# A change to a kernel

A Trainium2 kernel in raw Bass. Each change is traced through the code before it is run; then its result is given, and at the end why.

## The inputs

From the reference program:

~~~python
kernel_name = 'mk_recurrent_d2_jaxref_r8_718d5f'
~~~

The reference program's inputs, by name, type and shape:

~~~text
L0_attn_hidden_states: float32 [1, 1024, 256]
L0_attn_Wq: float32 [256, 2048]
L0_attn_bq: float32 [2048]
L0_attn_Wc: float32 [256, 1]
L0_attn_bc: float32 [1]
L0_attn_Wk: float32 [256, 128]
L0_attn_bk: float32 [128]
L0_attn_Wv: float32 [256, 128]
L0_attn_bv: float32 [128]
L0_attn_Wlk: float32 [256, 2048]
L0_attn_blk: float32 [2048]
L0_attn_Wlv: float32 [256, 2048]
L0_attn_blv: float32 [2048]
L0_attn_qn_w: float32 [128]
L0_attn_kn_w: float32 [128]
L0_attn_sink_k: float32 [16, 128]
L0_attn_sink_v: float32 [16, 128]
L0_attn_Wo: float32 [2048, 256]
L0_attn_bo: float32 [256]
L0_ffn_router_w: float32 [32, 256]
L0_ffn_gate_w: float32 [32, 96, 256]
L0_ffn_up_w: float32 [32, 96, 256]
L0_ffn_down_w: float32 [32, 256, 96]
L1_attn_Wq: float32 [2048, 256]
L1_attn_bq: float32 [2048]
L1_attn_Wk: float32 [512, 256]
L1_attn_bk: float32 [512]
L1_attn_Wv: float32 [512, 256]
L1_attn_bv: float32 [512]
L1_attn_Wo: float32 [256, 2048]
L1_attn_bo: float32 [256]
L1_attn_key_weights: float32 [32]
L1_ffn_weight: float32 [256, 256]
L1_ffn_lora_A: float32 [8, 16, 256]
L1_ffn_lora_B: float32 [8, 256, 16]
L1_ffn_router_w: float32 [8, 256]
~~~

## The kernel

This version passes the check below. Parts that the changes do not touch are left out, as marked.

~~~python
import numpy as np
import concourse.bass as bass
from concourse import mybir
from contextlib import ExitStack
F32 = mybir.dt.float32
BF16 = mybir.dt.bfloat16
FR = mybir.dt.float32r
I32 = mybir.dt.int32
U16 = mybir.dt.uint16
ALU = mybir.AluOpType
ACT = mybir.ActivationFunctionType
AX = mybir.AxisListType.X
P = 128
S = 1024
T = S // P
# ... lines 16 to 27 left out
G1, HPG, HD1 = 8, 4, 64
# ... lines 29 to 32 left out
def ge(eng, sem, value):
    if not isinstance(value, int) or value > 0:
        eng.wait_ge(sem, value)
class Link:
    def __init__(self, eng, sem, base=0):
        self.eng, self.sem, self.count, self.base = eng, sem, 0, base
# ... lines 39 to 57 left out
def build(nc, din, dout):
    with ExitStack() as ctx:
# ... lines 60 to 62 left out
        def sem(name):
            return ctx.enter_context(nc.semaphore(name))
# ... lines 65 to 70 left out
        ID = sb("ID", [P, P])
# ... lines 72 to 105 left out
        PS = ctx.enter_context(nc.psum_tensor("PS", [P, 8, 512], F32))
# ... lines 107 to 111 left out
        def load(sp, dst, src):
            sp.dma_start(dst, src).then_inc(consts, 16)
            loads["n"] = loads.get("n", 0) + 1
        def layer_norm(tag, XN, with_loads):
# ... lines 116 to 120 left out
            with nc.Block() as block:
                if with_loads:
                    @block.sync
                    def _(sp):
                        sp.dma_start(X[:], din["x"].rearrange("(t p) d -> p t d", p=P)).then_inc(x_loaded, 16)
                        sp.dma_start(ID[:], din["ident"]).then_inc(x_loaded, 16)
# ... lines 127 to 149 left out
                def _(dve):
# ... lines 151 to 161 left out
                    for t in range(T):
                        nc.vector.tensor_scalar(XN[:, t, :], X[:, t, :], MV[:, t, 0:1], SC[:, 1, t:t + 1],
                                                ALU.subtract, ALU.mult).then_inc(xn_ready, 1)
# ... lines 165 to 174 left out
                def _(act):
                    for t in range(T):
                        act.wait_ge(turned, t + 1)
                        nc.scalar.activation(XNT[:, :, t * P:(t + 1) * P],
                                             PS[:, t % 4, 0:D].rearrange("p (k n) -> p k n", k=KT),
                                             ACT.Copy).then_inc(copied, 1)
        def route(tag, LG, e0, E, K, compress):
# ... lines 182 to 208 left out
            with nc.Block() as block:
                @block.tensor
                def _(pe):
# ... lines 212 to 223 left out
                    if compress:
# ... lines 225 to 235 left out
                        nc.tensor.transpose(PS[:, 6, 0:C0], CKE[0:C0, 0:HD0], ID[0:C0, 0:C0]).then_inc(c_turn, 1)
# ... lines 237 to 242 left out
                def _(act):
                    if compress:
                        act.wait_ge(c_max, 1)
                        nc.scalar.activation(MROW[0:1, 0:S], MROW[0:1, 0:S], ACT.Exp).then_inc(c_exp, 1)
# ... lines 247 to 249 left out
                    nc.scalar.activation(WT[0:E, :].rearrange("e (j n) -> e j n", j=2), PS[0:E, 1:3, :],
                                         ACT.Copy).then_inc(w_copied, 1)
# ... lines 252 to 265 left out
                def _(dve):
                    v = nc.vector
                    if compress:
# ... lines 269 to 272 left out
                        row = MROW[0:1, 0:S].rearrange("p (c r) -> p c r", r=RB)
# ... lines 274 to 277 left out
                        v.tensor_tensor(row, row, small.unsqueeze(2).to_broadcast([1, C0, RB]),
                                        ALU.subtract).then_inc(c_max, 1)
# ... lines 280 to 290 left out
                    v.tensor_tensor(buf(6), buf(0), each(T8[:, :, 0]), ALU.subtract).then_inc(shifted, 1)
# ... lines 292 to 294 left out
                    src, dst, step = 3, 4, 1
                    while step < E:
# ... lines 297 to 299 left out
                        src, dst, step = dst, src, 2 * step
# ... lines 301 to 342 left out
        MROW = BIG[:, 0:S + P + C0]
# ... lines 344 to 374 left out
        with nc.Block() as block:
            @block.sync
            def _(sp):
                def step(g, p):
                    ge(sp, h_used, UN * (g - 1))
                    sp.dma_start(WG[:, p], din["gate_t"][:, bass.ds(g * QKV, QKV)]
                                 .rearrange("(k p) n -> p k n", p=P)).then_inc(w_loaded[p], 16)
                    sp.dma_start(WU[:, p], din["up_t"][:, bass.ds(g * QKV, QKV)]
                                 .rearrange("(k p) n -> p k n", p=P)).then_inc(w_loaded[p], 16)
                    sp.dma_start(WD[:, p], din["down_t"][bass.ds(g * QKV, QKV), :]
                                 .rearrange("(c p) n -> p c n", p=P)).then_inc(w_loaded[p], 16)
                    for c, a, b, e in pieces:
                        sp.dma_start(WX[a:b, p, c, :],
                                     wt_dram[bass.ds(g * EG + e, 1), :].to_broadcast([b - a, S])
                                     ).then_inc(w_loaded[p], 16)
# ... lines 390 to 404 left out
                def step(g, p):
                    pe.wait_ge(w_loaded[p], (g - p) * (8 * MOE_LOADS) + 16 * MOE_LOADS)
                    for c in range(CH):
                        for n in range(2):
                            v = g * UN + (2 * c + n)
                            s = (2 * c + n) % 2
                            for bank, w, used, done in ((4, WG, g_used, g_done), (5, WU, h_ready, u_done)):
                                ge(pe, used, v - 1)
                                for k in range(KT):
                                    ins = nc.tensor.matmul(PS[:, bank + 2 * s, :], w[:, p, k, c * P:(c + 1) * P],
                                                           XNT[:, k, n * 512:(n + 1) * 512],
                                                           start=(k == 0), stop=(k == KT - 1))
                                ins.then_inc(done, 1)
                            if c or n:
                                q = 2 * c + n - 1
                                down(v - 1, p, q // 2, q % 2, isinstance(g, int) and g == 0 and q < 2)
                            elif not (isinstance(g, int) and g == 0):
                                down(v - 1, 1 - p, CH - 1, 1, False)
# ... lines 423 to 429 left out
            def _(act):
                def step(g):
                    for q in range(UN):
                        v = g * UN + q
                        act.wait_ge(g_done, v + 1)
                        ge(act, h_ready, v - 1)
                        nc.scalar.activation(SG[:, q % 2, :], PS[:, 4 + 2 * (q % 2), :], ACT.Silu).then_inc(g_used, 1)
# ... lines 437 to 444 left out
            def _(dve):
                def step(g, p):
                    dve.wait_ge(w_loaded[p], (g - p) * (8 * MOE_LOADS) + 16 * MOE_LOADS)
                    for q in range(UN):
                        v = g * UN + q
                        c, n = q // 2, q % 2
                        dve.wait_ge(g_used, v + 1)
                        nc.vector.tensor_tensor(SG[:, q % 2, :], SG[:, q % 2, :],
                                                WX[:, p, c, n * 512:(n + 1) * 512], ALU.mult).then_inc(hu_link, 1)
                        dve.wait_ge(hu_link, v + 1)
                        dve.wait_ge(u_done, v + 1)
                        ge(dve, h_used, v - 1)
                        nc.vector.tensor_tensor(HU[:, q % 2, :], SG[:, q % 2, :], PS[:, 5 + 2 * (q % 2), :],
                                                ALU.mult).then_inc(h_ready, 1)
# ... lines 459 to 477 left out
        B_PJ, B_QK, B_S, B_PT, B_CTX = 0, 2, 3, 5, 6
# ... lines 479 to 481 left out
        with nc.Block() as block:
# ... lines 483 to 489 left out
            def _(dve):
# ... lines 491 to 496 left out
                for a in range(2):
                    v.tensor_tensor(C0T[:, :, a * HD0:(a + 1) * HD0], tcos,
                                    wn[:, a:a + 1, :].to_broadcast([P, T, HD0]), ALU.mult)
                    for b in range(2):
                        v.tensor_tensor(S0T[:, :, a * ROPE0 + 32 * b:a * ROPE0 + 32 * b + 32],
                                        tsin[:, :, 32 * b:32 * b + 32],
                                        wn[:, a:a + 1, 32 * (1 - b):32 * (1 - b) + 32].to_broadcast([P, T, 32]),
# ... lines 504 to 506 left out
        def real(h, n):
            return not isinstance(h, int) or 0 <= h < n
        with nc.Block() as block:
            @block.sync
            def _(sp):
                def step(h, p):
                    ge(sp, biased, T * (h - 1))
                    sp.dma_start(WR[:, p], din["w0"][:, bass.ds(h * QKV, QKV)]
                                 .rearrange("(k p) n -> p k n", p=P)).then_inc(wq_loaded[p], 16)
                    sp.dma_start(BR[:, p, :], din["b0"][bass.ds(h, 1), :].to_broadcast([P, QKV])
                                 ).then_inc(wq_loaded[p], 16)
# ... lines 518 to 523 left out
            def _(pe):
                def project(h, p, t):
                    if t == 0:
                        pe.wait_ge(wq_loaded[p], (h - p) * 16 + 32)
                    ge(pe, biased, T * h + t - 1)
                    for k in range(KT):
                        ins = nc.tensor.matmul(PS[:, B_PJ + t % 2, 0:QKV], XNT[:, k, t * P:(t + 1) * P],
                                               WR[:, p, k, :], start=(k == 0), stop=(k == KT - 1))
                    ins.then_inc(projected, 1)
                def turn(h, t):
                    pe.wait_ge(roped, 2 * h + (t // 4 + 1))
                    ge(pe, qkt_ready, T * h + t)
                    for a in range(2):
                        ins = nc.tensor.transpose(PS[:, B_QK, a * P:(a + 1) * P], ROT[:, t, a * P:(a + 1) * P], ID[:])
                    ins.then_inc(turned, 1)
                def scores(h, p, t):
                    b = B_S + t % 2
                    pe.wait_ge(qkt_ready, T * h + t + 1)
                    ge(pe, expd, T * h + t - 1)
# ... lines 543 to 550 left out
                def turn_p(h, t):
                    pe.wait_ge(p_ready, T * h + t + 1)
                    ge(pe, pt_ready, T * h + t)
                    for a in range(0 if t else 1, 2):
                        nc.tensor.transpose(PS[:, B_PT, a * P:(a + 1) * P], PB[:, t % 2, a * P:(a + 1) * P], ID[:])
                    nc.tensor.transpose(PS[0:C0 + 1, B_PT, 2 * P:3 * P], PB[:, t % 2, 2 * P:WIDTH0],
                                        ID[:]).then_inc(p_turned, 1)
                def values(h, p, t):
# ... lines 559 to 561 left out
                    if t % 4 == 0:
                        ge(pe, ctx_copied, 2 * h + t // 4 - 1)
# ... lines 564 to 569 left out
                def step(i, p):
                    for t in range(T):
                        if real(i, H0):
                            project(i, p, t)
                        h, u = lagged(i, t, LAG_TURN)
                        if real(h, H0):
                            turn(h, u)
                        h, u = lagged(i, t, LAG_SCORES)
                        if real(h, H0):
                            scores(h, 1 - p if t >= LAG_SCORES else p, u)
                        h, u = lagged(i, t, LAG_TURN_P)
                        if real(h, H0):
                            turn_p(h, u)
                        h, u = lagged(i, t, LAG_VALUES)
                        if real(h, H0):
                            values(h, 1 - p if t >= LAG_VALUES else p, u)
# ... lines 586 to 593 left out
            def _(dve):
                v = nc.vector
                def bias(h, p, t):
                    if t == 0:
                        dve.wait_ge(wq_loaded[p], (h - p) * 16 + 32)
                    ge(dve, ctx_done, T * (h - 2) + min(t + 2, T))
                    dve.wait_ge(projected, T * h + t + 1)
                    v.tensor_tensor(RAW[:, p, t, :], PS[:, B_PJ + t % 2, 0:QKV], BR[:, p, :],
# ... lines 602 to 613 left out
                def rope(h, p, f):
                    n = 2 * h + f
                    dve.wait_ge(swapped, n + 1)
                    ge(dve, turned, T * (h - 1) + 4 * f + 4)
                    tt = slice(4 * f, 4 * f + 4)
# ... lines 619 to 630 left out
                def normalise(h, t):
                    s, u = t % 2, T * h + t
                    dve.wait_ge(expd, u + 1)
                    v.reciprocal(RS[:, s, :], LS[:, s, :]).then_inc(recip_link, 1)
# ... lines 635 to 641 left out
                def step(i, p):
                    for t in range(T):
                        h, u = lagged(i, t, LAG_SCORES + 1)
                        if real(h, H0):
                            normalise(h, u)
                        if real(i, H0):
                            bias(i, p, t)
                        if t == 0 and real(i - 1, H0):
                            rope(i - 1, 1 - p, 0)
                        if t == 4 and real(i - 1, H0):
                            rope(i - 1, 1 - p, 1)
                        h, u = lagged(i, t, LAG_SCORES)
                        if real(h, H0):
                            maxima(h, u)
                        h, u = lagged(i, t, LAG_VALUES + 1)
                        if u % 4 == 3 and real(h, H0):
                            copy_ctx(h, u // 4)
                        if t == 4 and real(i, H0):
                            square_sums(i, p, 0)
                        if t == 0 and real(i - 1, H0):
                            square_sums(i - 1, 1 - p, 1)
# ... lines 663 to 670 left out
            def _(act):
                def square(h, p, f):
                    n = 2 * h + f
                    act.wait_ge(biased, T * h + 4 * f + 4)
                    ge(act, roped, n)
                    tt = slice(4 * f, 4 * f + 4)
# ... lines 677 to 680 left out
                def copy_qk(h, t):
                    act.wait_ge(turned, T * h + t + 1)
                    nc.scalar.activation(QKT[:, :, t * P:(t + 1) * P],
                                         PS[:, B_QK, 0:256].rearrange("p (a n) -> p a n", a=2),
                                         ACT.Copy).then_inc(qkt_ready, 1)
                def exps(h, t):
                    s, u = t % 2, T * h + t
                    act.wait_ge(maxed, u + 1)
                    ge(act, p_turned, u - 1)
# ... lines 690 to 693 left out
                def copy_pt(h, t):
                    s, u = t % 2, T * h + t
                    act.wait_ge(p_turned, u + 1)
                    ge(act, ctx_done, u - 1)
                    lo = 0 if t else P
                    nc.scalar.activation(PT0[:, s, lo:2 * P], PS[:, B_PT, lo:2 * P], ACT.Copy)
                    nc.scalar.activation(PT0[0:C0 + 1, s, 2 * P:3 * P], PS[0:C0 + 1, B_PT, 2 * P:3 * P],
                                         ACT.Copy).then_inc(pt_ready, 1)
                def step(i, p):
                    for t in range(T):
                        h, u = lagged(i, t, LAG_TURN)
                        if real(h, H0):
                            copy_qk(h, u)
                        h, u = lagged(i, t, LAG_SCORES)
                        if real(h, H0):
                            exps(h, u)
                        h, u = lagged(i, t, LAG_TURN_P)
                        if real(h, H0):
                            copy_pt(h, u)
                        if t == 3 and real(i, H0):
                            square(i, p, 0)
                        if t == 7 and real(i, H0):
                            square(i, p, 1)
# ... lines 717 to 724 left out
            def _(pool):
                g = nc.gpsimd
                def scale(h, p, f):
                    n = 2 * h + f
                    link = Link(pool, nrm_link, n * (RSQRT_TENSOR_STEPS + 1))
                    tt = slice(4 * f, 4 * f + 4)
                    pool.wait_ge(summed, n + 1)
                    r = NRM[:, 2, f, :]
                    rsqrt_tensor_steps(g, link, r, NRM[:, 0, f, :], NRM[:, 1, f, :], NRM[:, 3, f, :], NC)
                    x = RAW[:, p, tt, 0:256].rearrange("p t (a d) -> p a t d", a=2)
                    for a in range(2):
                        ins = g.tensor_tensor(x[:, a], x[:, a], r.rearrange("p (a t) -> p a t", a=2)[:, a, :]
                                              .unsqueeze(2).to_broadcast([P, 4, HD0]), ALU.mult)
                    link(ins)
                    sw = TMP[:].rearrange("p a n -> p (a n)")[:, 0:512].rearrange("p (t a d) -> p t a d", t=4, a=2)
                    for a in range(2):
                        for b in range(2):
                            ins = g.tensor_tensor(sw[:, :, a, 32 * b:32 * b + 32],
                                                  x[:, a, :, 32 * (1 - b):32 * (1 - b) + 32],
                                                  S0T[:, tt, a * ROPE0 + 32 * b:a * ROPE0 + 32 * b + 32], ALU.mult)
                    ins.then_inc(swapped, 1)
                def sinks(h, p):
                    ge(pool, scored, T * (h - 1))
                    g.tensor_copy(CK[:, p, C0:C0 + 1], SKT[:, bass.ds(h, 1)]).then_inc(sink_k_set, 1)
                    pool.wait_ge(sink_k_set, h + 1)
                    ge(pool, ctx_done, T * (h - 1))
                    g.tensor_copy(CV[C0:C0 + 1, p, :], SVR[C0:C0 + 1, bass.ds(h * HD0, HD0)]).then_inc(sink_v_set, 1)
                    pool.wait_ge(sink_v_set, h + 1)
                def step(i, p):
                    if real(i - 1, H0):
                        scale(i - 1, 1 - p, 1)
                    if real(i, H0):
                        sinks(i, p)
                        scale(i, p, 0)
# ... lines 759 to 764 left out
        def output(tag, OT, WO, store):
# ... lines 766 to 768 left out
            with nc.Block() as block:
# ... lines 770 to 777 left out
                def _(pe):
                    for t in range(T):
                        ge(pe, used_o, t - 1)
# ... lines 781 to 806 left out
        W16 = BIG[:, 0:S].rearrange("p (j n) -> p j n", j=2)
        AXW = BIG[:, S:2 * S].rearrange("p (j n) -> p j n", j=2)
        with nc.Block() as block:
            @block.tensor
            def _(pe):
# ... lines 812 to 820 left out
                for t in range(T):
                    ge(pe, f_silu, t - 3)
# ... lines 823 to 828 left out
            def _(act):
                act.wait_ge(f_wide, 1)
                nc.scalar.activation(W16, PS[:, 0:2, :], ACT.Copy).then_inc(f_w, 1)
# ... lines 832 to 835 left out
            def _(dve):
                dve.wait_ge(f_w, 1)
                dve.wait_ge(f_ax, 1)
                for j in range(2):
                    nc.vector.scalar_tensor_tensor(out=AXW[:, j, :], in0=PS[:, 2 + j, :], scalar=SCALING1,
# ... lines 841 to 850 stand in the diff
        BR1 = sb1("BR1", [P, 2, QKV])
        KW = sb1("KW", [P, 2, HPG])
        KC = sb1("KC", [P, HPG])
        T1 = sb1("T1", [P, T, 2 * HD1])
        C1T, S1T = T1[:, :, 0:HD1], T1[:, :, HD1:2 * HD1]
        WO1A = sb1("WO1A", [P, NPAIR // 2, D])
        WO1B = XNT[:].rearrange("p k s -> p (k s)").rearrange("p (h n) -> p h n", n=D)
# ... lines 858 to 868 stand in the diff
        q_turned, q_upper, q_split = sem("q1_turned"), sem("q1_upper"), sem("q1_split")
# ... lines 870 to 876 stand in the diff
        NT = 4
        B_PJ, B_O, B_M, B_ST, B_T = 0, 1, 2, 4, 7
        PIECES = []
        for half in range(2):
            for j in range(NT * (half + 1)):
                first = max(half * 512, j * P)
                PIECES.append((half, j, first, (half + 1) * 512 - first,
                               PIECES[-1][4] + PIECES[-1][3] if PIECES else 0))
        NC1 = len(PIECES)
        M_PIECES = [(t, 0, (t + 1) * P, True) for t in range(NT)]
        for t in range(NT, T):
            M_PIECES += [(t, 512, (t - NT + 1) * P, True), (t, 0, 512, False)]
# ... lines 889 to 895 stand in the diff
        SLOT_Q = (10, 11)
        HEADS_Q, HEADS_M, HEADS_MT = 3, 2, 1
# ... lines 898 to 903 stand in the diff
            @block.sync
            def _(sp):
                sp.dma_start(C1T, din["cos1"].rearrange("(t p) d -> p t d", p=P)).then_inc(t1_loaded, 16)
                sp.dma_start(S1T, din["sin1"].rearrange("(t p) d -> p t d", p=P)).then_inc(t1_loaded, 16)
                def load_weights(g, p):
                    if not isinstance(g, int) or g >= 2:
                        sp.wait_ge(biased, T * (g - 1))
                    sp.dma_start(WR1[:, p], din["w1"][:, bass.ds(g * QKV, QKV)]
                                 .rearrange("(k p) n -> p k n", p=P)).then_inc(w1_loaded[p], 16)
                    sp.dma_start(BR1[:, p, :], din["b1"][bass.ds(g, 1), :].to_broadcast([P, QKV])
                                 ).then_inc(w1_loaded[p], 16)
                    sp.dma_start(KW[:, p, :], din["kw"][bass.ds(g, 1), :].to_broadcast([P, HPG])
                                 ).then_inc(w1_loaded[p], 16)
                def step(i, p):
                    for hh in range(HPG):
                        n = HPG * i + hh
                        if hh == 0 and real(i + 1, G1):
                            load_weights(i + 1, 1 - p)
# ... lines 922 to 929 stand in the diff
                sp.dma_start(WO1A[:], wo1[:, 0:NPAIR // 2, :]).then_inc(wo1_loaded, 16)
                with sp.Fori(1, G1 - 2, 2) as i:
                    step(i, 1)
                    step(i + 1, 0)
# ... lines 934 to 939 stand in the diff
                def scores(n, hh, p, c):
                    half, j, first, w, _at = PIECES[c]
                    bank = PS[:, B_ST + c % 3, 0:w]
                    if c == 0:
# ... lines 944 to 955 stand in the diff
                def maxima(n, hh, p, g, c):
                    t, first, w, last = M_PIECES[c]
                    if c == 0:
                        pe.wait_ge(q_split, 2 * n + 1)
                        if hh == 0:
                            pe.wait_ge(k_split, 2 * g + 2)
                    if c == NT:
                        pe.wait_ge(q_split, 2 * n + 2)
                    ge(pe, m_reduced, NC1 * n + c - 1)
                    bank = PS[:, B_M + c % 2, 0:w]
                    ins = nc.tensor.matmul(bank, QH[0:HD1, hh, t * P:(t + 1) * P],
                                           KH[0:HD1, p, first:first + w], start=True, stop=not last)
                    if last:
                        ins = nc.tensor.matmul(bank[:, w - P:w], IDB[:], MASK1[:], start=False, stop=True)
                    ins.then_inc(m_scored, 1)
                def turn_maxima(n, s):
                    pe.wait_ge(m_ready, n + 1)
                    ge(pe, q_split, at_most(2 * (n + HEADS_Q - HEADS_MT - 1) + 1, 2 * NHEAD))
                    nc.tensor.transpose(PS[0:T, B_T, 0:P], MN[:, s, :], ID[:]).then_inc(m_turned, 1)
                def values(n, p, c):
# ... lines 976 to 984 stand in the diff
                def project(g, p, t):
                    if t == 0:
                        pe.wait_ge(w1_scaled, g + 1)
                        ge(pe, q_split, 2 * (HPG * (g - 1) + PJ_HH + HEADS_Q))
                    ge(pe, biased, T * g + t)
                    for k in range(KT):
# ... lines 991 to 996 stand in the diff
                        ge(pe, m_copied, HPG * (g - 1) + PJ_HH + HEADS_MT + 1)
                    else:
# ... lines 999 to 1005 stand in the diff
                        ge(pe, m_copied, n + HEADS_MT + 1)
                    if b == 1:
                        ge(pe, q_split, 2 * h)
                    if hh == PJ_HH:
# ... lines 1010 to 1016 stand in the diff
                        n = HPG * i + hh
                        for c in range(NC1):
                            if real(n, NHEAD):
                                scores(n, hh, p, c)
                            h, k, s, g = head_at(i, p, hh, HEADS_M)
                            if real(h, NHEAD):
                                maxima(h, k, s, g, c)
                            h, k, s, g = head_at(i, p, hh, HEADS_MT)
                            if c == SLOT_MT and real(h, NHEAD):
                                turn_maxima(h, k % 2)
                            h, k, s, g = head_at(i, p, hh, -1)
                            for piece in VALUES_LATE:
                                if c == 0 and real(h, NHEAD):
                                    values(h, s, piece)
                            for piece in VALUES.get(c, []):
                                if real(n, NHEAD):
                                    values(n, p, piece)
                            if hh == PJ_HH and real(i + 1, G1):
# ... lines 1035 to 1038 left out
                            h, k, s, g = head_at(i, p, hh, HEADS_Q)
                            if c in SLOT_Q and real(h, NHEAD):
                                turn_q(h, g, n, k, SLOT_Q.index(c), hh)
                for i in (-1, 0):
                    step(i, i % 2)
                with pe.Fori(1, G1 - 2, 2) as i:
                    step(i, 1)
                    step(i + 1, 0)
                step(G1 - 1, 1)
                step(G1, 0)
            @block.vector
            def _(dve):
                v = nc.vector
                def reduce_maxima(n, s, c):
                    t, _first, w, last = M_PIECES[c]
                    if c == 0:
                        ge(dve, m_turned, n - 1)
                    dve.wait_ge(m_scored, NC1 * n + c + 1)
                    dst = MN[:, s, t:t + 1] if t < NT or not last else MN2[:, s, t - NT:t - NT + 1]
                    v.tensor_reduce(dst, PS[:, B_M + c % 2, 0:w], AX, ALU.max, negate=True).then_inc(m_reduced, 1)
# ... lines 1059 to 1061 left out
                def bias(g, p, t):
                    if t == 0:
                        ge(dve, o_done, 2 * HPG * (g - 1))
                    ge(dve, roped, T * g + t - SWAPS + 1)
                    dve.wait_ge(projected, T * g + t + 1)
                    v.tensor_tensor(V1[:, p, t, 0:HD1], PS[:, B_PJ, NQ + HD1:QKV], BR1[:, p, NQ + HD1:QKV], ALU.add)
                    v.tensor_tensor(RAW1[:, t % SWAPS, :], PS[:, B_PJ, 0:NQ + HD1], BR1[:, p, 0:NQ + HD1],
                                    ALU.add).then_inc(biased, 1)
                def rope(g, t):
                    n = T * g + t
                    if t == 0:
                        ge(dve, q_turned, 2 * HPG * g)
                        ge(dve, k_turned, 2 * g)
                    dve.wait_ge(biased, n + 1)
                    dve.wait_ge(swapped, n + 1)
                    v.tensor_tensor(ROT1[:, t, :].rearrange("p (h d) -> p h d", d=HD1),
                                    RAW1[:, t % SWAPS, :].rearrange("p (h d) -> p h d", d=HD1),
                                    C1T[:, t:t + 1, :].to_broadcast([P, HPG + 1, HD1]), ALU.mult).then_inc(rope_link, 1)
                    dve.wait_ge(rope_link, n + 1)
# ... lines 1081 to 1102 stand in the diff
                        for c in range(NC1):
                            h, k, s, g = head_at(i, p, hh, HEADS_M)
                            if real(h, NHEAD):
                                reduce_maxima(h, k % 2, c)
                            h, k, s, g = head_at(i, p, hh, HEADS_Q - 1)
# ... lines 1108 to 1117 stand in the diff
                                if ROPE_LAG <= c < T + ROPE_LAG:
                                    rope(i + 1, c - ROPE_LAG)
                                for b in range(2):
                                    if c == SLOT_K[b] + 1:
                                        lower_k(i + 1, 1 - p, b)
                            h, k, s, g = head_at(i, p, hh, HEADS_Q)
                            if c == NC1 - 1 and real(h, NHEAD):
# ... lines 1125 to 1133 stand in the diff
                with dve.Fori(1, G1 - 2, 2) as i:
                    step(i, 1)
                    step(i + 1, 0)
                step(G1 - 1, 1)
                step(G1, 0)
            @block.scalar
            def _(act):
                def exps(n, c):
                    half, _j, _first, w, at = PIECES[c]
                    if c in (0, NT):
                        ge(act, o_done, 2 * n - 1 + half)
                    act.wait_ge(scored, NC1 * n + c + 1)
                    nc.scalar.activation(PT[:, at:at + w], PS[:, B_ST + c % 3, 0:w], ACT.Exp).then_inc(expd, 1)
                def copy_maxima(h, s):
# ... lines 1148 to 1162 stand in the diff
                        n = HPG * i + hh
                        for c in range(NC1):
                            if real(n, NHEAD):
                                exps(n, c)
# ... lines 1167 to 1172 stand in the diff
                            if c in SLOT_Q and real(h, NHEAD):
                                upper_q(h, k, SLOT_Q.index(c))
                for i in (-1, 0):
                    step(i, i % 2)
                with act.Fori(1, G1 - 2, 2) as i:
# ... lines 1178 to 1183 stand in the diff
                def scale_weights(g, p):
                    pool.wait_ge(w1_loaded[p], (g - p) * 24 + 48)
                    g_.tensor_tensor(KW[:, p, :], KW[:, p, :], KC[:], ALU.mult).then_inc(w1_link, 1)
                    pool.wait_ge(w1_link, g + 1)
                    for cols in [WR1[:, p, k, 0:NQ] for k in range(KT)] + [BR1[:, p, 0:NQ]]:
                        x = cols.rearrange("p (h d) -> p h d", d=HD1)
                        ins = g_.tensor_tensor(x, x, KW[:, p, :].unsqueeze(2).to_broadcast([P, HPG, HD1]), ALU.mult)
                    ins.then_inc(w1_scaled, 1)
                def swap(g, t):
                    n = T * g + t
                    pool.wait_ge(biased, n + 1)
                    ge(pool, roped, n - 1)
                    x = RAW1[:, t % SWAPS, :].rearrange("p (h d) -> p h d", d=HD1)
                    y = TMP[:, t % 2, 0:NQ + HD1].rearrange("p (h d) -> p h d", d=HD1)
                    for b in range(2):
                        ins = g_.tensor_tensor(y[:, :, 32 * b:32 * b + 32], x[:, :, 32 * (1 - b):32 * (1 - b) + 32],
                                               S1T[:, t:t + 1, 32 * b:32 * b + 32].to_broadcast([P, HPG + 1, 32]),
                                               ALU.mult)
                    ins.then_inc(swapped, 1)
                def step(g, p):
                    scale_weights(g, p)
                    for t in range(T):
                        swap(g, t)
                pool.wait_ge(ones_set, 1)
# ... lines 1208 to 1210 left out
                with pool.Fori(2, G1 - 1, 2) as g:
                    step(g, 0)
                    step(g + 1, 1)
        output("out1", OT1, [WO1A[:, c, :] for c in range(NPAIR // 2)] + [WO1B[:, c, :] for c in range(NPAIR // 2)],
               True)
def rope_tables(pos, half, rest, dim):
    inv = (np.float32(1.0) / np.power(np.float32(10000.0), np.arange(half, dtype=np.float32) * np.float32(2.0)
# ... lines 1218 to 1223 left out
def layouts(a):
# ... lines 1225 to 1242 left out
    q = a["L1_attn_Wq"].reshape(G1, HPG * HD1, D)
    k, v = (a[f"L1_attn_W{n}"].reshape(G1, HD1, D) for n in "kv")
    out["w1"] = c(np.concatenate([q, k, v], 1).reshape(G1 * QKV, D).T)
    out["b1"] = c(np.concatenate([a["L1_attn_bq"].reshape(G1, HPG * HD1), a["L1_attn_bk"].reshape(G1, HD1),
                                  a["L1_attn_bv"].reshape(G1, HD1)], 1))
    out["wo1"], out["bo1"] = c(a["L1_attn_Wo"].T), c(a["L1_attn_bo"])
    out["kw"] = c(a["L1_attn_key_weights"].reshape(G1, HPG))
# ... lines 1250 to 1265 left out
    out["cos0"], out["sin0"] = rope_tables(np.arange(S), ROPE0 // 2, HD0 - ROPE0, ROPE0)
    out["cos_e"], out["sin_e"] = rope_tables(ends, ROPE0 // 2, HD0 - ROPE0, ROPE0)
    out["cos1"], out["sin1"] = rope_tables(np.arange(S), HD1 // 2, 0, HD1)
    return out
def kernel(**inputs):
# ... lines 1271 to 1276 left out
    for name, a in layouts({k: _np.asarray(v) for k, v in inputs.items()}).items():
        arrays[f"in_{name}"] = a
        din[name] = nc.dram_tensor(f"in_{name}", a.shape, _mybir.dt.from_np(a.dtype), kind="ExternalInput").ap()
    out = nc.dram_tensor("out", (S, D), F32, kind="ExternalOutput").ap()
    build(nc, din, out)
    r = _run(nc, [arrays], core_ids=[0])
    return r.results[0]["out"].reshape(1, S, D)
~~~

## The check

Each version is built for the chip and then run in the instruction-level simulator with its race detector on. The run must end, and the outputs must be finite and agree with the reference within bounds. A version can fail by a data race, a semaphore race, a deadlock, NaN or inf, wrong values, a read of memory that it has not written, or a refusal by the build. The simulator fills memory that was never written with NaN and refuses most reads of bytes that still belong to an earlier tile.

## Change 1, to the kernel above

~~~diff
--- before.py
+++ after.py
@@ -841,10 +841,12 @@
                                                    in1=W16[:, j, :], op0=ALU.mult, op1=ALU.mult).then_inc(f_axw, 1)
         layer1_ffn.close()
         sb1 = allocator(ctx)
-        QH, QL = sb1("QH", [HD1 + 1, HPG, S], FR), sb1("QL", [HD1 + 1, HPG, S], FR)
-        KH, KL = sb1("KH", [HD1 + 1, 2, S], FR), sb1("KL", [HD1 + 1, 2, S], FR)
+        QH = sb1("QH", [P, HPG, S], FR)
+        QL = sb1("QL", [HD1 + 1, HPG, S], FR)
+        KHL = sb1("KHL", [P, 2, S], FR)
+        KH = sb1("KH", [HD1 + 1, 2, S], FR)
         PT = sb1("PT", [P, 36 * P])
-        V1 = sb1("V1", [P, 2, T, P])
+        V1 = sb1("V1", [P, 2, T, HD1 + 1])
         RAW1 = sb1("RAW1", [P, 3, QKV - HD1])
         ROT1 = sb1("ROT1", [P, T, QKV - HD1])
         WR1 = sb1("WR1", [P, 2, KT, QKV])
@@ -858,11 +860,13 @@
         MN = sb1("MN", [P, 2, T])
         MN2 = sb1("MN2", [P, 2, T // 2])
         MT = sb1("MT", [T, 2, P], FR)
-        RS1 = sb1("RS1", [HD1, 512])
+        recip_dram = nc.dram_tensor("reciprocals", (1, S), F32, kind="Internal").ap()
+        ROWS = sb1("ROWS", [P, S])
+        SR = sb1("SR", [P, 2, S // P])
         w1_loaded = [sem("w1_loaded_even"), sem("w1_loaded_odd")]
         t1_loaded, wo1_loaded, w1_scaled, w1_link = (sem("t1_loaded"), sem("wo1_loaded"), sem("w1_scaled"),
                                                      sem("w1_scale_link"))
-        ones_set = sem("ones_set")
+        ones_set, o_scaled = sem("ones_set"), sem("o1_scaled")
         projected, biased, swapped = sem("projected1"), sem("biased1"), sem("swapped1")
         rope_link, roped = sem("rope1_link"), sem("roped1")
         k_turned, k_upper, k_split = sem("k1_turned"), sem("k1_upper"), sem("k1_split")
@@ -870,7 +874,9 @@
         m_scored, m_reduced, m_ready = sem("m1_scored"), sem("m1_reduced"), sem("m1_ready")
         m_turned, m_copied, m_loaded = sem("m1_turned"), sem("m1_copied"), sem("m1_loaded")
         scored, expd = sem("scored1"), sem("expd1")
-        o_done, recip_done, o_scaled = sem("o1_done"), sem("recip1_done"), sem("o1_scaled")
+        o_done, o_copied, sum_copied = sem("o1_done"), sem("o1_copied"), sem("sum1_copied")
+        sum_spread, recip_done, recip_stored, recip_loaded = (sem("sum1_spread"), sem("recip1_done"), sem("recip1_row"),
+                                                           sem("recip1_loaded"))
         OT1 = BIG[:].rearrange("p (c s) -> p c s", c=NPAIR)
         NQ = HPG * HD1
         NHEAD = G1 * HPG
@@ -889,7 +895,8 @@
         SLOT_MT = 0
         VALUES = {2: [0], 3: [1], 4: [2], 5: [3], 7: [4, 5], 8: [6], 9: [7], 10: [8], 11: [9]}
         VALUES_LATE = [10, 11]
-        SLOT_SCALE = (6, 1)
+        SLOT_COPY = (6, 1)
+        SLOT_RECIP, SLOT_SCALE = 4, 10
         PJ_HH = 1
         ROPE_LAG = 2
         SLOT_K = (8, 10)
@@ -898,6 +905,8 @@
         SWAPS = 3
         def head_at(i, p, hh, ahead):
             return HPG * i + hh + ahead, (hh + ahead) % HPG, (p + (hh + ahead) // HPG) % 2, i + (hh + ahead) // HPG
+        def sum_row(hh):
+            return slice(HD1, HD1 + 1) if hh % 2 == 0 else slice(HD1 + 32, HD1 + 33)
         def at_most(count, limit):
             return min(count, limit) if isinstance(count, int) else count
         with nc.Block() as block:
@@ -922,8 +931,21 @@
                         h, slot, _s, _g = head_at(i, p, hh, HEADS_MT)
                         if real(h, NHEAD):
                             sp.wait_ge(m_copied, h + 1)
-                            sp.dma_start(QH[HD1:HD1 + 1, slot, :].bitcast(F32),
+                            sp.dma_start(QL[HD1:HD1 + 1, slot, :].bitcast(F32),
                                          MT[0:T, slot % 2, :].bitcast(F32)).then_inc(m_loaded, 16)
+                        h, slot, _s, _g = head_at(i, p, hh, -1)
+                        if real(h, NHEAD):
+                            row = ROWS[sum_row(slot)]
+                            sp.wait_ge(sum_copied, 2 * h + 2)
+                            sp.dma_start(SR[:, 0, :], row).then_inc(sum_spread, 16)
+                            sp.wait_ge(recip_done, h + 1)
+                            ge(sp, recip_loaded, 16 * h)
+                            sp.dma_start(recip_dram.rearrange("o (p c) -> (o p) c", p=P), SR[:, 1, :]
+                                         ).then_inc(recip_stored, 16)
+                            sp.wait_ge(recip_stored, 16 * h + 16)
+                            ge(sp, o_scaled, h)
+                            sp.dma_start(ROWS[0:HD1, :], recip_dram.to_broadcast([HD1, S])
+                                         ).then_inc(recip_loaded, 16)
                 for i in (-1, 0):
                     step(i, i % 2)
                 wo1 = din["wo1"].rearrange("(h p) n -> p h n", p=P)
@@ -934,6 +956,7 @@
                 sp.wait_ge(biased, T * G1)
                 sp.dma_start(WO1B, wo1[:, NPAIR // 2:NPAIR, :]).then_inc(wo1_loaded, 16)
                 step(G1 - 1, 1)
+                step(G1, 0)
                 sp.wait_ge(wo1_loaded, 32)
             @block.tensor
             def _(pe):
@@ -944,12 +967,11 @@
                         pe.wait_ge(m_loaded, 16 * (n + 1))
                         pe.wait_ge(ones_set, 1)
                     ge(pe, expd, NC1 * n + c - 2)
-                    kh, kl = KH[:, p, j * P:(j + 1) * P], KL[:, p, j * P:(j + 1) * P]
-                    qh, ql = QH[:, hh, first:first + w], QL[:, hh, first:first + w]
                     own = j * P >= half * 512
-                    nc.tensor.matmul(bank, kh, qh, start=True, stop=False)
-                    nc.tensor.matmul(bank, kl, qh, start=False, stop=False)
-                    ins = nc.tensor.matmul(bank, kh, ql, start=False, stop=not own)
+                    nc.tensor.matmul(bank, KHL[:, p, j * P:(j + 1) * P], QH[:, hh, first:first + w],
+                                     start=True, stop=False)
+                    ins = nc.tensor.matmul(bank, KH[:, p, j * P:(j + 1) * P], QL[:, hh, first:first + w],
+                                           start=False, stop=not own)
                     if own:
                         ins = nc.tensor.matmul(bank[:, 0:P], MASK1[:], IDB[:], start=False, stop=True)
                     ins.then_inc(scored, 1)
@@ -976,9 +998,9 @@
                     half, j, first, w, at = PIECES[c]
                     pe.wait_ge(expd, NC1 * n + c + 1)
                     if j == 0:
-                        ge(pe, o_scaled, 2 * n + half)
+                        ge(pe, o_copied, 2 * n + half)
                     end = j == NT * (half + 1) - 1
-                    ins = nc.tensor.matmul(PS[:, B_O, first - half * 512:512], V1[:, p, j, :], PT[:, at:at + w],
+                    ins = nc.tensor.matmul(PS[0:HD1 + 1, B_O, first - half * 512:512], V1[:, p, j, :], PT[:, at:at + w],
                                            start=(j == 0), stop=end)
                     if end:
                         ins.then_inc(o_done, 1)
@@ -991,6 +1013,8 @@
                         ins = nc.tensor.matmul(PS[:, B_PJ, 0:QKV], XNT[:, k, t * P:(t + 1) * P],
                                                WR1[:, p, k, :], start=(k == 0), stop=(k == KT - 1))
                     ins.then_inc(projected, 1)
+                def twice(cols):
+                    return cols.unsqueeze(1).to_broadcast([P, 2, HD1])
                 def turn_k(g, b):
                     pe.wait_ge(roped, T * g + NT * (b + 1))
                     if b == 0:
@@ -999,7 +1023,7 @@
                         pe.wait_ge(biased, T * g + T)
                     for t in range(NT * b, NT * b + NT):
                         ins = nc.tensor.transpose(PS[:, B_PJ if b else B_T, (t % NT) * P:(t % NT + 1) * P],
-                                                  ROT1[:, t, NQ - HD1:NQ + HD1], ID[:])
+                                                  twice(ROT1[:, t, NQ:NQ + HD1]), ID[:])
                     ins.then_inc(k_turned, 1)
                 def turn_q(h, g, n, slot, b, hh):
                     if b == 0 and hh != PJ_HH:
@@ -1010,7 +1034,7 @@
                         pe.wait_ge(k_split, 2 * g + 1 + b)
                     for t in range(NT * b, NT * b + NT):
                         ins = nc.tensor.transpose(PS[:, B_PJ if b else B_T, (t % NT) * P:(t % NT + 1) * P],
-                                                  ROT1[:, t, slot * HD1:(slot + 2) * HD1], ID[:])
+                                                  twice(ROT1[:, t, slot * HD1:(slot + 1) * HD1]), ID[:])
                     ins.then_inc(q_turned, 1)
                 def step(i, p):
                     for hh in range(HPG):
@@ -1081,22 +1105,30 @@
                     v.tensor_tensor(ROT1[:, t, :], ROT1[:, t, :], TMP[:, t % 2, 0:NQ + HD1], ALU.add)\
                         .then_inc(roped, 1)
                 def lower_k(g, p, b):
-                    dve.wait_ge(k_upper, 2 * g + b + 1)
+                    dve.wait_ge(k_upper, 4 * g + 2 * b + 2)
                     dst = slice(b * 512, b * 512 + 512)
-                    v.tensor_tensor(KL[0:HD1, p, dst], PS[HD1:P, B_PJ if b else B_T, :], KH[0:HD1, p, dst].bitcast(F32),
-                                    ALU.subtract).then_inc(k_split, 1)
+                    v.tensor_tensor(KHL[HD1:P, p, dst], PS[HD1:P, B_PJ if b else B_T, :],
+                                    KHL[HD1:P, p, dst].bitcast(F32), ALU.subtract).then_inc(k_split, 1)
                 def lower_q(h, slot, b):
                     dve.wait_ge(q_upper, 2 * h + b + 1)
                     dst = slice(b * 512, b * 512 + 512)
                     v.tensor_tensor(QL[0:HD1, slot, dst], PS[0:HD1, B_PJ if b else B_T, :],
                                     QH[0:HD1, slot, dst].bitcast(F32), ALU.subtract).then_inc(q_split, 1)
-                def scale(n, pair, hh, half):
+                def rows_of(pair, hh, cols):
+                    return OT1[HD1 * (hh % 2):HD1 * (hh % 2) + HD1, bass.ds(pair, 1), cols]
+                def copy_outputs(n, pair, hh, half):
                     dve.wait_ge(o_done, 2 * n + half + 1)
-                    v.reciprocal(RS1[:], PS[HD1:P, B_O, :]).then_inc(recip_done, 1)
-                    dve.wait_ge(recip_done, 2 * n + half + 1)
-                    v.tensor_tensor(OT1[HD1 * (hh % 2):HD1 * (hh % 2) + HD1, bass.ds(pair, 1),
-                                        half * 512:half * 512 + 512],
-                                    PS[0:HD1, B_O, :].unsqueeze(1), RS1[:].unsqueeze(1), ALU.mult).then_inc(o_scaled, 1)
+                    v.tensor_scalar(rows_of(pair, hh, slice(half * 512, half * 512 + 512)),
+                                    PS[0:HD1, B_O, :].unsqueeze(1), 1.0, None, ALU.mult).then_inc(o_copied, 1)
+                def reciprocals(n):
+                    dve.wait_ge(sum_spread, 16 * n + 16)
+                    ge(dve, recip_stored, 16 * n)
+                    v.reciprocal(SR[:, 1, :], SR[:, 0, :]).then_inc(recip_done, 1)
+                def scale(n, pair, hh):
+                    dve.wait_ge(o_copied, 2 * n + 2)
+                    dve.wait_ge(recip_loaded, 16 * n + 16)
+                    v.tensor_tensor(rows_of(pair, hh, slice(0, S)), rows_of(pair, hh, slice(0, S)),
+                                    ROWS[0:HD1, :].unsqueeze(1), ALU.mult).then_inc(o_scaled, 1)
                 def step(i, p):
                     for hh in range(HPG):
                         n = HPG * i + hh
@@ -1108,10 +1140,16 @@
                             if c == 0 and real(h, NHEAD):
                                 lower_q(h, k, 1)
                             h, k, s, g = head_at(i, p, hh, -1)
-                            if c == SLOT_SCALE[1] and real(h, NHEAD):
-                                scale(h, HPG // 2 * i + (hh - 1) // 2, k, 1)
-                            if c == SLOT_SCALE[0] and real(n, NHEAD):
-                                scale(n, HPG // 2 * i + hh // 2, hh, 0)
+                            pair = HPG // 2 * i + (hh - 1) // 2
+                            if real(h, NHEAD):
+                                if c == SLOT_COPY[1]:
+                                    copy_outputs(h, pair, k, 1)
+                                if c == SLOT_RECIP:
+                                    reciprocals(h)
+                                if c == SLOT_SCALE:
+                                    scale(h, pair, k)
+                            if c == SLOT_COPY[0] and real(n, NHEAD):
+                                copy_outputs(n, HPG // 2 * i + hh // 2, hh, 0)
                             if hh == PJ_HH and real(i + 1, G1):
                                 if c < T:
                                     bias(i + 1, 1 - p, c)
@@ -1125,9 +1163,7 @@
                                 lower_q(h, k, 0)
                 v.memset(KC[:], float(HD1) ** -0.5)
                 v.memset(KH[HD1:HD1 + 1, :, :].bitcast(F32), 1.0)
-                v.memset(KL[HD1:HD1 + 1, :, :].bitcast(F32), 0.0)
-                v.memset(QL[HD1:HD1 + 1, :, :].bitcast(F32), 0.0)
-                v.memset(V1[:, :, :, HD1:P], 1.0).then_inc(ones_set, 1)
+                v.memset(V1[:, :, :, HD1:HD1 + 1], 1.0).then_inc(ones_set, 1)
                 dve.wait_ge(t1_loaded, 32)
                 for i in (-1, 0):
                     step(i, i % 2)
@@ -1148,15 +1184,21 @@
                     act.wait_ge(m_turned, h + 1)
                     ge(act, m_loaded, 16 * (h - 1))
                     nc.scalar.activation(MT[:, s, :], PS[0:T, B_T, 0:P], ACT.Copy).then_inc(m_copied, 1)
+                def copy_sums(n, hh, half):
+                    act.wait_ge(o_copied, 2 * n + half + 1)
+                    ge(act, sum_spread, 16 * (n - 1))
+                    nc.scalar.activation(ROWS[sum_row(hh), half * 512:half * 512 + 512], PS[HD1:HD1 + 1, B_O, :],
+                                         ACT.Copy).then_inc(sum_copied, 1)
                 def upper_k(g, p, b):
                     ge(act, scored, NC1 * HPG * (g - 1))
                     act.wait_ge(k_turned, 2 * g + b + 1)
-                    nc.scalar.activation(KH[0:HD1, p, b * 512:b * 512 + 512], PS[HD1:P, B_PJ if b else B_T, :],
-                                         ACT.Copy).then_inc(k_upper, 1)
+                    dst, bank = slice(b * 512, b * 512 + 512), B_PJ if b else B_T
+                    nc.scalar.activation(KHL[:, p, dst], PS[:, bank, :], ACT.Copy).then_inc(k_upper, 1)
+                    nc.scalar.activation(KH[0:HD1, p, dst], PS[0:HD1, bank, :], ACT.Copy).then_inc(k_upper, 1)
                 def upper_q(h, slot, b):
                     ge(act, scored, NC1 * (h - HPG + 1))
                     act.wait_ge(q_turned, 2 * h + b + 1)
-                    nc.scalar.activation(QH[0:HD1, slot, b * 512:b * 512 + 512], PS[0:HD1, B_PJ if b else B_T, :],
+                    nc.scalar.activation(QH[:, slot, b * 512:b * 512 + 512], PS[:, B_PJ if b else B_T, :],
                                          ACT.Copy).then_inc(q_upper, 1)
                 def step(i, p):
                     for hh in range(HPG):
@@ -1167,6 +1209,11 @@
                             h, k, s, g = head_at(i, p, hh, HEADS_MT)
                             if c == SLOT_MT and real(h, NHEAD):
                                 copy_maxima(h, k % 2)
+                            h, k, s, g = head_at(i, p, hh, -1)
+                            if c == SLOT_COPY[1] and real(h, NHEAD):
+                                copy_sums(h, k, 1)
+                            if c == SLOT_COPY[0] and real(n, NHEAD):
+                                copy_sums(n, hh, 0)
                             if hh == PJ_HH and c in SLOT_K and real(i + 1, G1):
                                 upper_k(i + 1, 1 - p, SLOT_K.index(c))
                             h, k, s, g = head_at(i, p, hh, HEADS_Q)
@@ -1178,6 +1225,7 @@
                     step(i, 1)
                     step(i + 1, 0)
                 step(G1 - 1, 1)
+                step(G1, 0)
             @block.gpsimd
             def _(pool):
                 g_ = nc.gpsimd
~~~

### Trace

1. Diff inventory, in order.
- Allocation: QH becomes [P,HPG,S]; KL goes; KHL [P,2,S] is new; V1's last dim goes from 128 to 65.
- RS1 goes. ROWS [P,S], SR [P,2,8] and a DRAM row `recip_dram` come.
- Semaphores: o_copied, sum_copied, sum_spread, recip_stored and recip_loaded are added; o_scaled moves.
- SLOT_COPY=(6,1), SLOT_RECIP=4, SLOT_SCALE=10; `sum_row` gives partition 64 or 96.
- SP: the maxima row goes to QL row 64. A chain spread, store, broadcast is added, plus `step(G1, 0)`.
- PE scores: two matmuls replace three. PE values: waits on o_copied and writes PS[0:65, B_O]. Transposes take `twice(...)`.
- DVE: lower_k works in place on KHL[64:128]; copy_outputs, reciprocals and scale replace the old scale; memsets shrink.
- ACT: copy_sums is new; upper_k does two copies; upper_q copies 128 partitions; `step(G1, 0)` is added.

2. Space. QH+QL+KH+KL per partition were 16+16+8+8 KiB, and QH+QL+KHL+KH are the same. V1 goes from 2·8·128·4=8192 to 2·8·65·4=4160 bytes. RS1's 2048 become 4096+64. The net is a fall of 1920 bytes.

3. Scores algebra. After `twice`, PSUM rows 0–63 and 64–127 both hold the transposed key. `activation(KHL[:, p, dst], PS[:, bank, :])` puts the rounded key in both halves, and lower_k replaces rows 64–127 by the remainder. QH holds the rounded query twice. So KHL·QH is kh·qh+kl·qh. KH (ones in row 64) times QL (row 64 from MT) gives kh·ql plus the negated maximum. All three old products are there, and every row read has a writer.

4. k_upper counts. Each upper_k raises it by 2, so call (g,b) ends at 4g+2b+2, the value in `dve.wait_ge(k_upper, 4 * g + 2 * b + 2)`. g=0: 2 and 4; g=7: 30 and 32. lower_k's PSUM and SBUF inputs both start at partition 64, and only one is in PSUM.

5. QL row 64 reuse. Is the row of head h-4 still being read when the DMA for h lands? `sp.wait_ge(m_copied, h + 1)` follows turn_maxima(h), which PE issues in head h-1, after all of scores(h-4). MATMULs complete in program order according to the Trainium skill's TensorE page, so that read is over.

6. DMA chain. For head h: sum_copied 2h+2, spread to SR[:,0], recip_done h+1, store, `sp.wait_ge(recip_stored, 16 * h + 16)`, then `ge(sp, o_scaled, h)`, broadcast. SR[:,0] is rewritten only after recip_done of the previous head; SR[:,1] waits `recip_stored, 16 * n`; the DRAM row waits `recip_loaded, 16 * h`; ROWS[0:64] waits for the earlier scale. Each semaphore has one DMA in flight, so full multiples of 16 are met by the intended DMA alone.

7. ROWS rows 64 and 96. copy_sums(n) waits for sum_spread 16(n-1), meaning heads 0..n-2 were spread; the same-parity row was last used by n-2. Head 2: 16, so head 0 is done. Head 31: 480, so head 29 is done.

8. Does the SP chain stall the others? In DVE head n, slot 10, scale(n-1) needs recip_loaded 16n. That needs sum_copied 2n, made by ACT at slot 1, and reciprocals at slot 4. SP's earlier wait in that iteration, m_copied n+2, comes from ACT slot 0. The WO1B load waits biased T·G1=64, produced in DVE step 6, whose scale work is served by SP's loop, which includes step 6. The last head, 31, is finished by `step(G1, 0)` on SP, ACT and DVE with real(31,32) true. No cycle shows.

9. B_O (bank 1) now has three users: PE writes rows 0–64, DVE copy_outputs reads rows 0–63, ACT copy_sums reads row 64. The order DVE then ACT is given by `act.wait_ge(o_copied, 2 * n + half + 1)`. What orders ACT's read before PE's next write? PE's lines are `pe.wait_ge(expd, NC1 * n + c + 1)` and `if j == 0: ge(pe, o_copied, 2 * n + half)`. Nothing in values waits on sum_copied.

10. First trip, n=0. Piece 3 ends half 0 at PE slot 5 and makes o_done 1. DVE at slot 6 copies and makes o_copied 1. ACT, after exps(0,6), waits for o_copied 1 and then reads PS[64:65, B_O]. PE at slot 7 runs values piece 4 (half 1, j=0): expd 5 and o_copied 1. Thus the same o_copied increment frees both the ACT read and the PE `start=True` write into row 64 of that bank.

11. Could expd order them indirectly? ACT issues exps(0,6), copy_sums, exps(0,7). PE would need expd 8 before piece 4. Scores at c=7 waits for 12·0+7-2=5, piece 4 for 5, piece 5 for 6. Only scores at c=10 waits for 8, too late. Maxima at c=7 waits for m_reduced of its reduction 5, a DVE action with no wait on copy_sums. SP's wait on sum_copied does not reach PE's slot 7 either: its broadcast is consumed by DVE scale at slot 10 of the following head.

12. The other half. For n=1, piece 11 of head 0 at PE slot 0 makes o_done 2; DVE slot 1 makes o_copied 2; ACT reads after exps(1,1). PE slot 2, piece 0, needs expd 13 (exps(1,0)) and o_copied 2. exps(1,1) need not be over, let alone the copy behind it. A middle head, n=14, half 0: ACT's read and PE's piece 4 are both freed by o_copied 29, with PE's expd at 173, which is exps(14,4). At n=31 the half 0 sum is exposed likewise at o_copied 63; its half 1 has no later write of attention values.

13. Severity. The PE write and the ACT read share bank 1 and the quadrant of partitions 64–95, the same bytes even. The PSUM page of the Trainium skill says such simultaneous access is an error, with colliding reads returning wrong data; if PE goes first, the sum is that of the other half.

14. Remaining places. V1's ones column 64 is written by `v.memset(V1[:, :, :, HD1:HD1 + 1], 1.0)` with ones_set, awaited before scores. copy_outputs into OT1 and the later in-place scale run on DVE with `dve.wait_ge(o_copied, 2 * n + 2)` between. Whether the builder takes the broadcast 3-D input of transpose cannot be settled from the printed lines; as an access pattern it is dim 0 plus element steps, which the engine's encoding has room for.

15. Weighing. The removed guard, o_scaled, used to cover every reader of B_O; its replacement o_copied covers only DVE. The unordered ACT read occurs on every head from the first, independent of schedule as far as ordering goes. Wrong sums would be a consequence. The forecast is a data race on PSUM bank B_O between copy_sums and the next values matmul.

Verdict before the run: it fails with a data race (chance of passing: 4 in 100).

### Result

The version was refused by the build.

~~~text
AssertionError: matmul: the stationary operand (lhsT) lowers to [[2560, 128], [0, 2], [1, 64]], which must be a [K, M] pattern with exactly one free dimension (got 3 dims including the partition dim); slice or rearrange lhsT so its free dims merge (the compiler back end: "RHS AP can only have one free dimension")
  line 961, in build: @block.tensor
  line 1067, in _: step(i, i % 2)
  line 1062, in step: turn_k(i + 1, SLOT_K.index(c))
  line 1025, in turn_k: ins = nc.tensor.transpose(PS[:, B_PJ if b else B_T, (t % NT) * P:(t % NT + 1) * P],
~~~

## Trying a fix

The message names lhsT as [[2560, 128], [0, 2], [1, 64]]: 2560 is ROT1's row of T·(QKV−HD1) = 8·320, and [0, 2] is the repeat added by `twice`. A stationary operand takes one free dimension, and a step of 0 cannot merge with [1, 64]. `turn_k` reaches it first; `turn_q` has the same slip. The repair must give both PSUM halves the transpose without that pattern: two 64-column transposes do so, keeping readers and counts. A hidden fault and a suspected one are mended too. Steps 9 to 13 hold: `values` needs `sum_copied`. For odd heads, `scale` reads OT1 from partition 64 and ROWS from 0, which the Trainium skill's VectorE page says is refused. Each head's sums and reciprocals therefore use the ROWS half of its outputs.

~~~diff
--- before.py
+++ after.py
@@ -907,5 +907,7 @@
             return HPG * i + hh + ahead, (hh + ahead) % HPG, (p + (hh + ahead) // HPG) % 2, i + (hh + ahead) // HPG
         def sum_row(hh):
-            return slice(HD1, HD1 + 1) if hh % 2 == 0 else slice(HD1 + 32, HD1 + 33)
+            return slice(HD1 * (hh % 2), HD1 * (hh % 2) + 1)
+        def recip_rows(hh):
+            return slice(HD1 * (hh % 2), HD1 * (hh % 2) + HD1)
         def at_most(count, limit):
             return min(count, limit) if isinstance(count, int) else count
@@ -945,5 +947,5 @@
                             sp.wait_ge(recip_stored, 16 * h + 16)
                             ge(sp, o_scaled, h)
-                            sp.dma_start(ROWS[0:HD1, :], recip_dram.to_broadcast([HD1, S])
+                            sp.dma_start(ROWS[recip_rows(slot), :], recip_dram.to_broadcast([HD1, S])
                                          ).then_inc(recip_loaded, 16)
                 for i in (-1, 0):
@@ -999,5 +1001,5 @@
                     pe.wait_ge(expd, NC1 * n + c + 1)
                     if j == 0:
-                        ge(pe, o_copied, 2 * n + half)
+                        ge(pe, sum_copied, 2 * n + half)
                     end = j == NT * (half + 1) - 1
                     ins = nc.tensor.matmul(PS[0:HD1 + 1, B_O, first - half * 512:512], V1[:, p, j, :], PT[:, at:at + w],
@@ -1014,6 +1016,4 @@
                                                WR1[:, p, k, :], start=(k == 0), stop=(k == KT - 1))
                     ins.then_inc(projected, 1)
-                def twice(cols):
-                    return cols.unsqueeze(1).to_broadcast([P, 2, HD1])
                 def turn_k(g, b):
                     pe.wait_ge(roped, T * g + NT * (b + 1))
@@ -1023,6 +1023,8 @@
                         pe.wait_ge(biased, T * g + T)
                     for t in range(NT * b, NT * b + NT):
-                        ins = nc.tensor.transpose(PS[:, B_PJ if b else B_T, (t % NT) * P:(t % NT + 1) * P],
-                                                  twice(ROT1[:, t, NQ:NQ + HD1]), ID[:])
+                        for top in (0, HD1):
+                            ins = nc.tensor.transpose(PS[top:top + HD1, B_PJ if b else B_T,
+                                                         (t % NT) * P:(t % NT + 1) * P],
+                                                      ROT1[:, t, NQ:NQ + HD1], ID[:])
                     ins.then_inc(k_turned, 1)
                 def turn_q(h, g, n, slot, b, hh):
@@ -1034,6 +1036,8 @@
                         pe.wait_ge(k_split, 2 * g + 1 + b)
                     for t in range(NT * b, NT * b + NT):
-                        ins = nc.tensor.transpose(PS[:, B_PJ if b else B_T, (t % NT) * P:(t % NT + 1) * P],
-                                                  twice(ROT1[:, t, slot * HD1:(slot + 1) * HD1]), ID[:])
+                        for top in (0, HD1):
+                            ins = nc.tensor.transpose(PS[top:top + HD1, B_PJ if b else B_T,
+                                                         (t % NT) * P:(t % NT + 1) * P],
+                                                      ROT1[:, t, slot * HD1:(slot + 1) * HD1], ID[:])
                     ins.then_inc(q_turned, 1)
                 def step(i, p):
@@ -1129,5 +1133,5 @@
                     dve.wait_ge(recip_loaded, 16 * n + 16)
                     v.tensor_tensor(rows_of(pair, hh, slice(0, S)), rows_of(pair, hh, slice(0, S)),
-                                    ROWS[0:HD1, :].unsqueeze(1), ALU.mult).then_inc(o_scaled, 1)
+                                    ROWS[recip_rows(hh), :].unsqueeze(1), ALU.mult).then_inc(o_scaled, 1)
                 def step(i, p):
                     for hh in range(HPG):
~~~

Each transpose now has [1, 64] as its only free dimension, and both PSUM halves are filled before the one increment. `sum_copied` follows `o_copied`, so it frees B_O from both readers. In ROWS, head n's first sum follows scale(n-2) through `o_copied`, and its broadcast follows its own spread through `recip_done`. No buffer grows. The main risks are the builder's handling of a transpose output at partition 64 and an unseen fault in the DMA chain; a pass is more likely than not. Chance of passing: 70 in 100.

The patched version was refused by the build.

~~~text
DOES NOT COMPILE: (Matmult: I-4277)Source Kernel "kernel:"File "kernel.py",line 1026 [INTERNAL_ERROR] [NCC_IBIR151] PSUM partition on transpose matrix multiplication outputs must be 0, got partition 64 instead!
[cut]
~~~

### A second try, on top of the first

The run shows the first cause was right and its patch fell short: the [0, 2] pattern is gone, but line 1026, in `turn_k`, now transposes into PS[64:128]. The message says PSUM partition 0 is required and 64 was given. The pass with `top` equal to HD1 brings this about, and `turn_q` has the same pass. The repair can fill both SBUF halves from one transpose at partition 0. ACT can write either half from PS[0:64], as `copy_outputs` does on DVE. `lower_k` then subtracts KHL[64:128] from PS[0:64], one PSUM and one SBUF input, with differing starts as before change 1. The added copy in `upper_k` and `upper_q` carries no increment, so `k_upper` stays at 4g+2b+2 and `q_upper` at 2h+b+1.

~~~diff
--- before.py
+++ after.py
@@ -1023,8 +1023,6 @@
                         pe.wait_ge(biased, T * g + T)
                     for t in range(NT * b, NT * b + NT):
-                        for top in (0, HD1):
-                            ins = nc.tensor.transpose(PS[top:top + HD1, B_PJ if b else B_T,
-                                                         (t % NT) * P:(t % NT + 1) * P],
-                                                      ROT1[:, t, NQ:NQ + HD1], ID[:])
+                        ins = nc.tensor.transpose(PS[0:HD1, B_PJ if b else B_T, (t % NT) * P:(t % NT + 1) * P],
+                                                  ROT1[:, t, NQ:NQ + HD1], ID[:])
                     ins.then_inc(k_turned, 1)
                 def turn_q(h, g, n, slot, b, hh):
@@ -1036,8 +1034,6 @@
                         pe.wait_ge(k_split, 2 * g + 1 + b)
                     for t in range(NT * b, NT * b + NT):
-                        for top in (0, HD1):
-                            ins = nc.tensor.transpose(PS[top:top + HD1, B_PJ if b else B_T,
-                                                         (t % NT) * P:(t % NT + 1) * P],
-                                                      ROT1[:, t, slot * HD1:(slot + 1) * HD1], ID[:])
+                        ins = nc.tensor.transpose(PS[0:HD1, B_PJ if b else B_T, (t % NT) * P:(t % NT + 1) * P],
+                                                  ROT1[:, t, slot * HD1:(slot + 1) * HD1], ID[:])
                     ins.then_inc(q_turned, 1)
                 def step(i, p):
@@ -1112,5 +1108,5 @@
                     dve.wait_ge(k_upper, 4 * g + 2 * b + 2)
                     dst = slice(b * 512, b * 512 + 512)
-                    v.tensor_tensor(KHL[HD1:P, p, dst], PS[HD1:P, B_PJ if b else B_T, :],
+                    v.tensor_tensor(KHL[HD1:P, p, dst], PS[0:HD1, B_PJ if b else B_T, :],
                                     KHL[HD1:P, p, dst].bitcast(F32), ALU.subtract).then_inc(k_split, 1)
                 def lower_q(h, slot, b):
@@ -1198,11 +1194,13 @@
                     act.wait_ge(k_turned, 2 * g + b + 1)
                     dst, bank = slice(b * 512, b * 512 + 512), B_PJ if b else B_T
-                    nc.scalar.activation(KHL[:, p, dst], PS[:, bank, :], ACT.Copy).then_inc(k_upper, 1)
+                    nc.scalar.activation(KHL[0:HD1, p, dst], PS[0:HD1, bank, :], ACT.Copy)
+                    nc.scalar.activation(KHL[HD1:P, p, dst], PS[0:HD1, bank, :], ACT.Copy).then_inc(k_upper, 1)
                     nc.scalar.activation(KH[0:HD1, p, dst], PS[0:HD1, bank, :], ACT.Copy).then_inc(k_upper, 1)
                 def upper_q(h, slot, b):
                     ge(act, scored, NC1 * (h - HPG + 1))
                     act.wait_ge(q_turned, 2 * h + b + 1)
-                    nc.scalar.activation(QH[:, slot, b * 512:b * 512 + 512], PS[:, B_PJ if b else B_T, :],
-                                         ACT.Copy).then_inc(q_upper, 1)
+                    dst, bank = slice(b * 512, b * 512 + 512), B_PJ if b else B_T
+                    nc.scalar.activation(QH[0:HD1, slot, dst], PS[0:HD1, bank, :], ACT.Copy)
+                    nc.scalar.activation(QH[HD1:P, slot, dst], PS[0:HD1, bank, :], ACT.Copy).then_inc(q_upper, 1)
                 def step(i, p):
                     for hh in range(HPG):
~~~

Every transpose in the second layer now starts at PSUM partition 0 and has one free dimension in its stationary operand. ACT executes its copies in order, so the later increment also covers the earlier copy, as in `copy_pt`. Banks are still freed only by `k_split` and `q_split`, after all readers. No buffer or semaphore total changes. What remains is a fault that the refusals hid, most likely in the reciprocal DMA chain or in the backend's view of a reshaped transfer. Chance of passing: 77 in 100.

The patched version passed the check.

The run confirms that the patched version builds and passes; it was not run on a chip. The patch cures the refusal and keeps the two-matmul scores, giving up the single 128-partition ScalarE copy. The first try's "must give both PSUM halves" is false: PS[0:64] suffices. Its "Steps 9 to 13 hold" is too broad, since step 11 miscounts one wait, as told below. "Only by `k_split` and `q_split`" is false too: `m_copied` and `biased` also free these banks.

## Why change 1 failed

The builder's assertion decides the case: the data operand of a PE transpose stands as the stationary operand, so its free dimensions have to merge. The replaced lines passed one contiguous slice of 128 columns per transpose, which met that rule and filled all PSUM partitions from 0. The back end's rule, which refused the first try, is that the output of a float32 transpose such as these starts at PSUM partition 0.

On a chip. The build refuses this version, so no program exists and nothing reaches a chip.

The trace in hindsight. Step 14 went wrong. It reached the broadcast input of transpose and excused it as "dim 0 plus element steps, which the engine's encoding has room for", and said the printed lines could not settle it. The printed code gives the shape, a zero-step dim over a 64-wide one, and the replaced lines were single slices, which was reason to doubt it. A refusal ranks before any race, so step 15's forecast missed the result. Step 3 also took the duplicated halves as delivered.

Steps 9 to 13 found a real gap by the code: `values` waits on o_copied and not on sum_copied. Step 11's "Only scores at c=10 waits for 8" is false: values piece 7, at slot 9, waits for expd 8 as well. That is still after piece 4 at slot 7, so the gap stands. No run shows it; the patched version waits on sum_copied. Step 4 compared start partitions for lower_k, but no step did so for `scale`, whose two SBUF inputs start at 64 and 0 for odd heads. The patched version aligns them. Step 8's finding of no cycle agrees with the patched version, which ran to its end with the added order.

To carry over. When a change swaps a plain slice for a broadcast or unsqueezed view as the data operand of a PE transpose or the lhsT of a matmul, write out its [step, count] pairs and check that the free dims merge into one, before any ordering work. If such a float32 transpose is then split, check that each output still starts at PSUM partition 0.
